# A change to a kernel

A Trainium2 kernel in raw Bass for eight cores. Each change is traced through the code before it is run; then its result is given, and at the end why.

## The inputs

From the reference program:

~~~python
kernel_name = 'mk_seq_preln_d1_jaxref_1024_ffd16d'
def setup_inputs(seed: int = 0):
    np.random.seed(seed)
    _w = jnp.asarray
    def _L0_attn_setup():
        import jax, jax.numpy as jnp
        import numpy as np
        HEADS = 16
        key = jax.random.key(seed)
        k1, k2, k3 = jax.random.split(key, 3)
        B, N, C = (4, 4096, 1024)
        x = jax.random.normal(k1, (B, N, C), dtype=jnp.float32)
        w_qkv = jax.random.normal(k2, (3 * C, C), dtype=jnp.float32) * C ** (-0.5)
        w_proj = jax.random.normal(k3, (C, C), dtype=jnp.float32) * C ** (-0.5)
        b_proj = jnp.zeros((C,), dtype=jnp.float32)
        return {'x': x, 'w_qkv': w_qkv, 'w_proj': w_proj, 'b_proj': b_proj}
    _L0_attn_in = _L0_attn_setup()
    def _L0_ffn_setup():
        import jax, jax.numpy as jnp
        import numpy as np
        B, S, D = (4, 2048, 1024)
        N_EXPERTS, EXPERT_SIZE = (16, 256)
        WIDTH = N_EXPERTS * EXPERT_SIZE
        key = jax.random.key(seed)
        k_x, k_w1, k_w2, k_g = jax.random.split(key, 4)
        x = jax.random.normal(k_x, (B, S, D), dtype=jnp.float32)
        w1 = jax.random.normal(k_w1, (D, WIDTH), dtype=jnp.float32) / np.sqrt(D).astype(np.float32)
        b1 = jnp.zeros((WIDTH,), dtype=jnp.float32)
        w2 = jax.random.normal(k_w2, (WIDTH, D), dtype=jnp.float32) / np.sqrt(WIDTH).astype(np.float32)
        b2 = jnp.zeros((D,), dtype=jnp.float32)
        return {'x': x, 'w1': w1, 'b1': b1, 'w2': w2, 'b2': b2}
    _L0_ffn_in = _L0_ffn_setup()
    _d = {
        "L0_attn_x": _L0_attn_in["x"],
        "L0_attn_w_qkv": _L0_attn_in["w_qkv"],
        "L0_attn_w_proj": _L0_attn_in["w_proj"],
        "L0_attn_b_proj": _L0_attn_in["b_proj"],
        "L0_ffn_w1": _L0_ffn_in["w1"],
        "L0_ffn_b1": _L0_ffn_in["b1"],
        "L0_ffn_w2": _L0_ffn_in["w2"],
        "L0_ffn_b2": _L0_ffn_in["b2"],
    }
    _x0 = _d["L0_attn_x"]
    _d["L0_attn_x"] = jax.random.normal(jax.random.fold_in(jax.random.key(seed), 1), (8, 4096, 1024), dtype=_x0.dtype)
    del _x0
    return _d
~~~

## The kernel

This version passes the check below. Parts that the changes do not touch are left out, as marked.

~~~python
import numpy as np
from contextlib import ExitStack
import concourse.bass as bass
import concourse.mybir as mybir
from concourse.bass_utils import run_bass_kernel_spmd
F32 = mybir.dt.float32
BF16 = mybir.dt.bfloat16
AF = mybir.ActivationFunctionType
ALU = mybir.AluOpType
B = 8
N = 4096
C = 1024
CK = C // 128
W = 4096
WK = W // 128
NB = 512
# ... lines 17 to 23 left out
KB = 1024
def gq(i, j):
    if i < 2:
        return 8 * i + j
    if i < 5:
        return 24 * i + j
    if i == 5:
        return (120, 121, 122, 123, 140, 181, 182, 183)[j]
    return 184 + j if i == 6 else 173 + j
def gkv(i, s, jt):
    if i == 0:
        return 16 + 4 * jt + s
    if i == 1:
        return 32 + 4 * s + jt
    if i < 5:
# ... lines 39 to 47 stand in the diff
    return (f + 1) // 4
def evicted_by_scalar(f):
    return f + 1 - (f + 1) // 4
def scaled_by_vector(b, c):
# ... lines 52 to 56 left out
NG = 192
NPRE = 2
def build_nc():
    nc = bass.Bass("TRN2", target_bir_lowering=False)
    xb_h = nc.dram_tensor("xb", [NBLK, 128, CK, NB], F32, kind="ExternalInput")
    wq_h = nc.dram_tensor("wq", [128, CK, C], F32, kind="ExternalInput")
    wkv_h = nc.dram_tensor("wkv", [4, 128, CK, 512], F32, kind="ExternalInput")
    wp_h = nc.dram_tensor("wp", [128, CK, C], F32, kind="ExternalInput")
# ... lines 65 to 67 left out
    w2_h = nc.dram_tensor("w2", [NQ, 128, QW, C], F32, kind="ExternalInput")
# ... lines 69 to 80 left out
    with st:
        def S(name):
            return st.enter_context(nc.semaphore(name))
        base = (nc.sbuf_base + 63) // 64 * 64
        def AT(name, shape, dt, off):
            return nc.alloc_sbuf_tensor_at(name, shape, dt, offset=base + off)
        O_W1 = 0
        O_WK = 64 * KB
        O_WV = 80 * KB
        O_WP = 96 * KB
        O_WQ = 112 * KB
        O_KV = 128 * KB
        O_XA = 144 * KB
        O_L0 = 160 * KB
        O_L1 = 168 * KB
        O_QO = 176 * KB
        O_T = 184 * KB
# ... lines 98 to 105 left out
        wq_sb = AT("wq_sb", [128, CK, C], BF16, O_WQ)
        kt = AT("kt", [128, NSUB, C], BF16, O_KV)
        vt = AT("vt", [128, NSUB, C], BF16, O_KV + 8 * KB)
        xa = AT("xa", [128, 2, CK, NB], BF16, O_XA)
        lnx0 = AT("lnx0", [128, CK, NB], BF16, O_L0)
        lnx1 = AT("lnx1", [128, CK, NB], BF16, O_L1)
        lnx7 = AT("lnx7", [128, CK, NB], BF16, O_XA + 8 * KB)
        lnx = [lnx0, lnx1, lnx0, lnx1, lnx0, lnx1, lnx0, lnx7]
        qpre = AT("qpre", [128, 2, 4, NB], BF16, O_W1)
        qlate = AT("qlate", [128, 3, 4, NB], BF16, O_WV)
        qout = AT("qout", [128, 2, 4, NB], BF16, O_QO)
        xsq = AT("xsq", [128, 2, NB], BF16, O_T)
        sumx = AT("sumx", [128, NB], F32, O_T + 2 * KB)
        sums = AT("sums", [128, NB], F32, O_T + 4 * KB)
        hl = AT("hl", [128, 4, NB], BF16, O_T + 6 * KB)
        hf = AT("hf", [128, 2, NB], BF16, O_T + 6 * KB)
        fold_a = AT("fold_a", [128, NB], F32, O_T + 8 * KB)
        var = AT("var", [128, NB], F32, O_T + 10 * KB)
        rstd = AT("rstd", [128, NB], F32, O_T + 12 * KB)
        tmp = [AT("tmp0", [128, NB], F32, O_T + 14 * KB), AT("tmp1", [128, NB], F32, O_D)]
        x0f = AT("x0f", [128, CK, NB], F32, O_W1)
        xc0 = AT("xc0", [128, CK, NB], BF16, O_W1 + 16 * KB)
        sqp = AT("sqp", [128, NPRE, CK, NB], BF16, O_W1 + 24 * KB)
# ... lines 129 to 134 stand in the diff
        w2_sb = [AT("w2_0", [128, QW, C], BF16, O_WK), AT("w2_1", [128, QW, C], BF16, O_WV),
                 AT("w2_2", [128, QW, C], BF16, O_WP), AT("w2_3", [128, QW, C], BF16, O_WQ)]
        m_raw = AT("m_raw", [128, CK, C], BF16, O_WK)
        m_sb = AT("m_sb", [128, CK, C], BF16, O_KV)
# ... lines 139 to 143 left out
        fold_b = AT("fold_b", [128, NB], F32, O_T + 2 * KB)
        tmp2v = AT("tmp2v", [128, NB], F32, O_T)
        tmp2p = AT("tmp2p", [128, NB], F32, O_T + 2 * KB)
        tmp2 = AT("tmp2", [128, 2, NB], F32, O_T + 4 * KB)
        ln2 = AT("ln2", [128, CK, NB], BF16, O_T + 8 * KB)
        dsum = AT("dsum", [128, NB], F32, O_KA)
        zt = AT("zt", [128, NB], F32, O_KA + 2 * KB)
        dhl = AT("dhl", [128, 2, NB], BF16, O_D)
        sumx2 = AT("sumx2", [128, NB], F32, O_KA)
        sums2 = AT("sums2", [128, NB], F32, O_KA + 2 * KB)
        var2 = AT("var2", [128, NB], F32, O_KA)
        rstd2 = AT("rstd2", [128, NB], F32, O_KA + 2 * KB)
# ... lines 156 to 165 left out
        PB = [st.enter_context(nc.psum_tensor(f"PB{k}", [128, 512], F32)) for k in range(8)]
        PSX = PB[6]
        PSS = PB[7]
        s_ones = S("s_ones")
        s_cst = S("s_cst")
        s_wq = [S(f"s_wq{k}") for k in range(CK)]
        s_wkv = [S(f"s_wkv{k}") for k in range(4)]
        s_w1 = S("s_w1")
        s_wp = S("s_wp")
        s_w2 = [S(f"s_w2_{k}") for k in range(NQ)]
# ... lines 176 to 181 stand in the diff
        s_xadd = S("s_xadd")
        s_shl = S("s_shl")
        s_fold = S("s_fold")
        s_fold2 = S("s_fold2")
        s_folded2 = S("s_folded2")
        s_mmst = S("s_mmst")
        s_msq = S("s_msq")
        s_rowv = S("s_rowv")
        s_rstd = S("s_rstd")
        s_rown = S("s_rown")
        s_pa1 = S("s_pa1")
        s_lnx = S("s_lnx")
        s_mmg = S("s_mmg")
        s_gev = S("s_gev")
# ... lines 196 to 243 left out
        def dve_then(inst):
            inst.then_inc(s_dve, 1)
            n_dve[0] += 1
            nc.vector.wait_ge(s_dve, n_dve[0])
        def act_then(inst):
# ... lines 249 to 254 stand in the diff
            return (None, tmp2[:, 0, :], None, tmp2[:, 1, :], None, tmp2p[:, :],
                    tmp2[:, 0, :], tmp2[:, 1, :])[c]
# ... lines 257 to 265 stand in the diff
                mm = T.matmul(PSS[:, :], onesA[:, :], sqp[:, i, c, :],
                              start=(c == 0), stop=(c == CK - 1))
                if c == CK - 1:
# ... lines 269 to 276 stand in the diff
                    T.matmul(PSS[:, :], onesA[:, :], hf[:, 1, :],
                             start=True, stop=True).then_inc(s_mmst, 1)
                    return
                T.matmul(PSX[:, :], onesA[:, :], hl[:, 0, :], start=True, stop=False)
                T.matmul(PSX[:, :], onesA[:, :], hl[:, 1, :], start=False, stop=True)
                T.matmul(PSS[:, :], onesA[:, :], hl[:, 2, :], start=True, stop=False)
                T.matmul(PSS[:, :], onesA[:, :], hl[:, 3, :],
                         start=False, stop=True).then_inc(s_mmst, 1)
            def q_first(i):
# ... lines 286 to 313 stand in the diff
                    T.wait_ge(s_lnx, 8 * i + 8)
                for jt in range(first, last):
                    g = gkv(i, s, jt)
# ... lines 317 to 323 stand in the diff
                                      start=(c == 0), stop=(c == CK - 1))
# ... lines 325 to 331 stand in the diff
                                  kt[:, s, p * 128:(p + 1) * 128],
                                  start=(n == 0 and p % 4 == 0),
                                  stop=(n == NT - 1 and p % 4 == 3), skip_group_check=True)
                mm.then_inc(s_mmctx, 1)
            def ksums():
                T.wait_ge(s_khl, 1)
                T.wait_ge(s_lnx, 8 * NBLK)
                for j in range(CK):
                    for k in range(2):
                        mm = T.matmul(PSX[:, j:j + 1], khl[:, k, j * 128:(j + 1) * 128],
# ... lines 342 to 369 left out
            def proj(b):
                for j in range(CK):
# ... lines 372 to 377 left out
                    for p in range(CK):
                        if j == 0:
                            T.wait_ge(s_qz, 8 * b + p + 1)
                        mm = T.matmul(PB[4 + j % 2][:, :], m_sb[:, p, j * 128:(j + 1) * 128],
                                      qz[:, p, :], start=(p == 0), stop=(p == CK - 1))
                    mm.then_inc(s_mmproj, 1)
            def stats2(b):
                T.wait_ge(s_shl2, b + 1)
                if b >= 1:
                    T.wait_ge(s_lnx2, 8 * b)
                    T.matmul(PSX[:, :], onesA[:, :], hf2[:, 0, :], start=True, stop=True)
# ... lines 389 to 391 left out
                T.matmul(PSX[:, :], onesA[:, :], hl2[:, 0, :], start=True, stop=False)
                T.matmul(PSX[:, :], onesA[:, :], hl2[:, 1, :], start=False, stop=True)
# ... lines 394 to 396 left out
            def ffn1_first():
                T.wait_ge(s_w1, 16 * 8)
                for c in range(CK):
# ... lines 400 to 406 stand in the diff
                            mm.then_inc(s_mmf1, 1)
            def ffn1(b, k, wl):
                n = WK * b + QW * k + wl
# ... lines 410 to 414 left out
                for c in range(CK):
                    if w == 0:
                        T.wait_ge(s_lnx2, 8 * b + c + 1)
                    mm = T.matmul(PB[n % 2][:, :], w1_sb[:, w // 4, c, (w % 4) * 128:(w % 4 + 1) * 128],
                                  ln2[:, c, :], start=(c == 0), stop=(c == CK - 1))
                mm.then_inc(s_mmf1, 1)
            def ffn2(b, k, d):
# ... lines 422 to 426 left out
                for wl in range(QW):
                    if d == 0:
                        T.wait_ge(s_hev, WK * b + QW * k + wl + 1)
                    mm = T.matmul(PB[2 + m % 2][:, :],
# ... lines 431 to 433 left out
            T.wait_ge(s_ones, 1)
            for c in range(CK):
                stats_tile(0, c)
# ... lines 437 to 442 stand in the diff
            for jt in range(4):
                for s in range(NSUB):
                    kvproj(0, s, jt, jt + 1)
                    if jt == 3 and s >= 1:
                        context(s - 1)
            for s in range(NSUB):
                kvproj(1, s, 0, 2)
                if s == 1:
                    stats(2)
                kvproj(1, s, 2, 4)
                context(NSUB + s - 1)
            for i in range(NPRE, NBLK):
# ... lines 455 to 457 left out
                elif i == 5:
                    for j in range(4):
                        qproj(5, j)
# ... lines 461 to 472 stand in the diff
                    kvproj(i, s, 3, 4)
                    context(NSUB * i + s - 1)
            qproj(7, 0)
# ... lines 476 to 495 left out
            for b in range(NBLK):
                nxt = b + 1
                for k in range(NQ):
                    for wl in range(QW):
                        if b == 0 and k == 0 and wl == 0:
                            ffn1_first()
                        elif b == 0 and k == 0 and wl < 4:
# ... lines 503 to 513 left out
        def scalar_program():
            A = nc.scalar
            def square_direct(i, c):
                if i == 0:
                    A.wait_ge(s_x0[c], 16)
# ... lines 519 to 524 stand in the diff
                if c == 0:
                    A.wait_ge(s_xa[i % 2], 16 * (i // 2))
                if c >= 2:
                    A.wait_ge(s_sadd, 7 * n + max(1, c - 2))
                elif n >= 1:
                    A.wait_ge(s_sadd, 7 * n - 1 + c)
                A.activation(xsq[:, c % 2, :], xa[:, i % 2, c, :], AF.Square).then_inc(s_sqp, 1)
            def fold_sums(i):
                n = i - NPRE
                A.wait_ge(s_xadd, 7 * n + 7)
                A.wait_ge(s_mmst, i)
                A.activation(fold_a[0:64, :], sumx[64:128, :], AF.Copy)
                A.wait_ge(s_sadd, 7 * n + 7)
                A.activation(fold_a[64:128, :], sums[0:64, :], AF.Copy).then_inc(s_fold, 1)
            def fold_sums2(b):
                A.wait_ge(s_xadd2, 7 * b + 7)
                A.activation(fold_b[0:64, :], sumx2[64:128, :], AF.Copy)
                A.wait_ge(s_sadd2, 8 * b + 8)
# ... lines 543 to 563 stand in the diff
                else:
                    if i >= 2 and j % 4 == 0:
                        A.wait_ge(s_qst[hf], 16 * (i - 1))
                    dst = qout[:, hf, j % 4, :]
                A.activation(dst, PB[gbank(g)][:, :], AF.Relu).then_inc(s_gev, 1)
            def evict_kv(i, s, jt):
                g = gkv(i, s, jt)
                n = NSUB * i + s
                A.wait_ge(s_mmg, g + 1)
                if jt == 0 and n >= NSUB:
                    A.wait_ge(s_mmctx, n - NSUB + 1)
                    A.wait_ge(s_kacc, n - NSUB + 1)
                if jt < 2:
                    A.activation(kt[:, s, jt * 512:(jt + 1) * 512], PB[gbank(g)][:, :],
                                 AF.Relu).then_inc(s_gev, 1)
                else:
                    A.activation(vt[:, s, (jt - 2) * 512:(jt - 1) * 512], PB[gbank(g)][:, :],
                                 AF.Copy).then_inc(s_gev, 1)
            def context_out():
                A.wait_ge(s_mmctx, NT)
                A.wait_ge(s_khl, 1)
                for q in range(2):
                    pv = PB[4 + q][:, :].rearrange("p (a b) -> p a b", b=128)
                    A.activation(ctxbd[0:64, 4 * q:4 * q + 4, 0:64], pv[0:64, :, 0:64], AF.Copy)
                    last = A.activation(ctxbd[64:128, 4 * q:4 * q + 4, 64:128],
                                        pv[64:128, :, 64:128], AF.Copy)
                last.then_inc(s_ctxe, 1)
            def evict_fold(f):
                A.wait_ge(s_mmfold, f + 1)
                A.activation(m_raw[:, f // 2, (f % 2) * 512:(f % 2 + 1) * 512],
                             PB[4 + f % 4][:, :], AF.Copy).then_inc(s_meva, 1)
            def zrecip(b):
# ... lines 596 to 600 left out
                A.activation(zt[:, :], PB[4][:, :], AF.Ln, bias=epsZ[:, 0:1]).then_inc(s_zln, 1)
                A.wait_ge(s_zln, b + 1)
                A.activation(zt[:, :], zt[:, :], AF.Exp, scale=-1.0).then_inc(s_z, 1)
            def square2(b, j):
# ... lines 605 to 607 left out
                A.activation(sq2[:, :], x1[b % 2][:, j, :], AF.Square).then_inc(s_sq2, 1)
            def rows2(b):
                A.wait_ge(s_mmst2, b + 1)
                A.activation(var2[:, :], PSX[:, :], AF.Square, scale=1.0 / C).then_inc(s_msq2, 1)
                A.wait_ge(s_rowv2, b + 1)
                act_then(A.activation(var2[:, :], var2[:, :], AF.Ln, bias=epsA[:, 0:1]))
                A.activation(rstd2[:, :], var2[:, :], AF.Exp, scale=-0.5).then_inc(s_rstd2, 1)
            def evict_h(b, k, wl):
# ... lines 616 to 620 left out
                A.activation(h[:, wl, :], PB[bank][:, :], AF.Relu,
                             bias=b1c[:, QW * k + wl:QW * k + wl + 1]).then_inc(s_hev, 1)
            A.wait_ge(s_ones, 1)
            A.activation(warm[:, :], epsA[:, :], AF.Ln)
            for c in range(CK):
                square_direct(0, c)
            rows(0)
# ... lines 628 to 639 stand in the diff
                    if jt == 3:
                        square(2, 2 * s)
                        square(2, 2 * s + 1)
            for s in range(NSUB):
                for jt in range(4):
                    evict_kv(1, s, jt)
                    if s == 0 and jt == 0:
                        fold_sums(2)
                    if s == 1 and jt == 1:
                        rows(2)
            for i in range(NPRE, NBLK):
                if i < 5:
                    for j in range(CK):
                        evict_q(i, j)
                        square(i + 1, j)
                elif i == 5:
                    for j in range(4):
                        evict_q(5, j)
                        square(6, j)
                elif i == 6:
                    evict_q(5, 4)
                    square(7, 5)
                    square(7, 6)
                for s in range(NSUB):
                    for jt in range(4):
# ... lines 665 to 672 stand in the diff
                            if jt < 2:
                                square(7, jt)
                            elif jt == 2:
                                square(7, 2)
# ... lines 677 to 679 left out
                        if i == 6 and s == 0 and jt == 0:
                            square(7, 7)
                        if i == 5 and s == 1 and jt == 2:
                            rows(6)
                        if i == 6 and s == 1 and jt == 1:
                            rows(7)
            evict_q(7, 0)
            context_out()
            evict_q(7, 1)
            for r in range(4):
# ... lines 690 to 692 left out
                evict_q(7, 2 + r)
# ... lines 694 to 696 left out
            evict_q(5, 5)
            evict_q(5, 6)
            evict_q(5, 7)
            evict_q(6, 0)
            for j in range(CK):
                square2(0, j)
            for j in range(1, 4):
                evict_q(6, j)
            rows2(0)
            for j in range(4, CK):
                evict_q(6, j)
            for b in range(NBLK):
                nxt = b + 1
                for k in range(NQ):
# ... lines 711 to 714 left out
                    if k == 2 and nxt < NBLK:
                        for j in range(CK):
                            square2(nxt, j)
                        fold_sums2(nxt)
# ... lines 719 to 731 stand in the diff
                for c in range(1, CK):
                    if c == 1:
                        V.tensor_tensor(sumx[:, :], xa[:, i % 2, 0, :], xa[:, i % 2, 1, :],
                                        ALU.add).then_inc(s_xadd, 1)
                        V.wait_ge(s_sqp, 8 * i + 2)
                        V.tensor_tensor(sums[:, :], xsq[:, 0, :], xsq[:, 1, :],
                                        ALU.add).then_inc(s_sadd, 1)
                        continue
                    V.wait_ge(s_xadd, 7 * n + c - 1)
                    V.tensor_tensor(sumx[:, :], sumx[:, :], xa[:, i % 2, c, :],
                                    ALU.add).then_inc(s_xadd, 1)
                    V.wait_ge(s_sqp, 8 * i + c + 1)
                    V.wait_ge(s_sadd, 7 * n + c - 1)
                    V.tensor_tensor(sums[:, :], sums[:, :], xsq[:, c % 2, :],
                                    ALU.add).then_inc(s_sadd, 1)
                V.wait_ge(s_xadd, 7 * n + 7)
                V.wait_ge(s_sadd, 7 * n + 7)
                V.wait_ge(s_mmst, i)
                if folded(i):
                    V.wait_ge(s_fold, n + 1)
                    V.tensor_tensor(sumx[0:64, :], sumx[0:64, :], fold_a[0:64, :], ALU.add)
                    dve_then(V.tensor_tensor(sums[64:128, :], sums[64:128, :], fold_a[64:128, :],
                                             ALU.add))
                    V.tensor_copy(hf[0:64, 0, :], sumx[0:64, :])
                    dve_then(V.tensor_copy(hf[64:128, 1, :], sums[64:128, :]))
                    V.tensor_tensor(hf[64:128, 0, :], sumx[0:64, :], hf[0:64, 0, :], ALU.subtract)
# ... lines 758 to 793 stand in the diff
                                ALU.mult).then_inc(s_pa1, 1)
            def apply(i):
                V.wait_ge(s_rown, i + 1)
                V.wait_ge(s_mmg, gkv(i - 2, 3, 3) + 1)
                scale(i, 0)
                for c in range(CK):
                    if c + 1 < CK:
                        scale(i, c + 1)
                    V.wait_ge(s_pa1, 8 * i + c + 1)
                    V.tensor_tensor(lnx[i][:, c, :], tmp[c % 2][:, :], PSX[:, :],
                                    ALU.add).then_inc(s_lnx, 1)
            def ksum_split():
                V.wait_ge(s_lnx, 8 * NBLK)
# ... lines 807 to 809 left out
                dve_then(V.tensor_copy(khl[:, 0, :].rearrange("p (j a) -> p j a", j=CK), kp))
# ... lines 811 to 813 left out
            def ksum_out():
                V.wait_ge(s_mmD, 1)
                V.tensor_copy(kperm[:, :], PSX[:, 0:CK]).then_inc(s_D, 1)
            def evict_fold(f):
                V.wait_ge(s_mmfold, f + 1)
                V.tensor_copy(m_raw[:, f // 2, (f % 2) * 512:(f % 2 + 1) * 512],
                              PB[4 + f % 4][:, :]).then_inc(s_mevd, 1)
            def den_sum(b, j):
                if j == 0:
# ... lines 823 to 825 left out
                    V.tensor_scalar(dsum[:, :], qz[:, 0, :], kperm[:, 0:1], None,
                                    ALU.mult).then_inc(s_dsum, 1)
                else:
                    V.wait_ge(s_dsum, 8 * b + j)
                    V.scalar_tensor_tensor(dsum[:, :], qz[:, j, :], kperm[:, j:j + 1], dsum[:, :],
                                           ALU.mult, ALU.add).then_inc(s_dsum, 1)
# ... lines 832 to 837 left out
            def qscale(b, p):
                if p == 0:
                    V.wait_ge(s_z, b + 1)
                V.tensor_tensor(qz[:, p, :], qz[:, p, :], zt[:, :], ALU.mult).then_inc(s_qz, 1)
            def sadd2(b, j):
# ... lines 843 to 845 left out
                else:
                    V.wait_ge(s_sadd2, 8 * b + j)
                    V.tensor_tensor(sums2[:, :], sums2[:, :], sq2[:, :],
                                    ALU.add).then_inc(s_sadd2, 1)
            def residual(b):
# ... lines 851 to 853 left out
                for j in range(CK):
# ... lines 855 to 857 left out
                    V.scalar_tensor_tensor(xb[:, j, :], PB[4 + j % 2][:, :], bprojc[:, j:j + 1],
                                           xb[:, j, :], ALU.add, ALU.add).then_inc(s_x1, 1)
                    if j >= 1:
                        sadd2(b, j - 1)
            def fold_add2(b):
# ... lines 863 to 866 left out
                V.tensor_tensor(sums2[64:128, :], sums2[64:128, :], fold_b[64:128, :],
                                ALU.add).then_inc(s_folded2, 1)
# ... lines 869 to 887 left out
            def row_var2(b):
                V.wait_ge(s_msq2, b + 1)
                V.scalar_tensor_tensor(var2[:, :], PSS[:, :], 1.0 / C, var2[:, :],
                                       ALU.mult, ALU.subtract).then_inc(s_rowv2, 1)
            def row_shift2(b):
                V.wait_ge(s_rstd2, b + 1)
                V.scalar_tensor_tensor(PSX[:, :], PSX[:, :], -1.0 / C, rstd2[:, :],
                                       ALU.mult, ALU.mult).then_inc(s_rown2, 1)
            def scale2(c):
# ... lines 897 to 900 left out
                V.tensor_tensor(tmp2v[:, :], x1[0][:, c, :], rstd2[:, :],
                                ALU.mult).then_inc(s_pmv, 1)
            def shift2(b, c):
# ... lines 904 to 913 left out
                V.tensor_tensor(ln2[:, c, :], src, PSX[:, :], ALU.add).then_inc(s_lnx2, 1)
            def output(b, k, d):
# ... lines 916 to 918 left out
                if k == 0:
                    V.scalar_tensor_tensor(xb[:, d, :], PB[2 + m % 2][:, :], b2c[:, d:d + 1],
                                           xb[:, d, :], ALU.add, ALU.add).then_inc(s_oev, 1)
                else:
                    V.wait_ge(s_oev, m - 7)
                    V.tensor_tensor(xb[:, d, :], xb[:, d, :], PB[2 + m % 2][:, :],
                                    ALU.add).then_inc(s_oev, 1)
            V.memset(onesA[:, :], 1.0)
            V.memset(bones[:, :], 0.0)
# ... lines 928 to 941 stand in the diff
            for r in range(4):
                den_sum(0, 2 * r)
                den_sum(0, 2 * r + 1)
# ... lines 945 to 992 left out
        def gpsimd_program():
            G = nc.gpsimd
            def background(n):
                if n < 8:
                    G.dma_start(w1_sb[:, n, :, :], w1_d[n, :, :, :]).then_inc(s_w1, 16)
                else:
                    k = n - 8
                    G.dma_start(wp_sb[:, 4 * k:4 * k + 4, :],
# ... lines 1001 to 1007 stand in the diff
                    G.wait_ge(s_kacc, n)
                    G.tensor_tensor(kacc[:, :], kacc[:, :], kt[:, s, :],
                                    ALU.add).then_inc(s_kacc, 1)
            def xsum2(b):
                xb = x1[b % 2]
                G.wait_ge(s_qz, 8 * b + 8)
                G.wait_ge(s_x1, 8 * b + 2)
                G.tensor_tensor(sumx2[:, :], xb[:, 0, :], xb[:, 1, :],
                                ALU.add).then_inc(s_xadd2, 1)
                for j in range(2, CK):
                    G.wait_ge(s_x1, 8 * b + j + 1)
                    G.wait_ge(s_xadd2, 7 * b + j - 1)
                    G.tensor_tensor(sumx2[:, :], sumx2[:, :], xb[:, j, :],
                                    ALU.add).then_inc(s_xadd2, 1)
            def scale2(b, c):
                if scaled_by_vector(b, c):
                    return
                if c <= 1:
                    G.wait_ge(s_rstd2, b + 1)
                if c < 2 or b == 0:
                    G.wait_ge(s_mmst2, b + 1)
                if b == 0 and c >= 6:
                    G.wait_ge(s_lnx2, (2, 4)[c - 6])
                elif b >= 1 and c >= 2:
                    G.wait_ge(s_lnx2, 8 * b + c - 1)
                G.tensor_tensor(scaled(b, c), x1[b % 2][:, c, :], rstd2[:, :],
                                ALU.mult).then_inc(s_pm, 1)
# ... lines 1035 to 1043 stand in the diff
            for i in range(NBLK):
                if i + 2 < NBLK:
                    if i >= 1:
                        G.wait_ge(s_lnx, 8 * (i + 1))
                    if i == 1:
                        G.wait_ge(s_qpre[0], 16)
                        G.wait_ge(s_qpre[1], 16)
                    G.dma_start(xa[:, i % 2, :, :], xb_d[i + 2, :, :, :]).then_inc(s_xa[i % 2], 16)
# ... lines 1052 to 1056 left out
            G.wait_ge(s_m, 16 * CK)
            G.dma_start(w2_sb[0][:, :, :], w2_d[0, :, :, :]).then_inc(s_w2[0], 16)
            G.dma_start(w2_sb[2][:, :, :], w2_d[2, :, :, :]).then_inc(s_w2[2], 16)
# ... lines 1060 to 1062 left out
            for k in range(3):
                G.wait_ge(s_qlate[k], 16)
            G.dma_start(w2_sb[1][:, :, :], w2_d[1, :, :, :]).then_inc(s_w2[1], 16)
            G.wait_ge(s_mmg, NG)
            G.wait_ge(s_q, 32)
            G.dma_start(w2_sb[3][:, :, :], w2_d[3, :, :, :]).then_inc(s_w2[3], 16)
            for b in range(1, NBLK):
                xsum2(b)
                for c in range(CK):
                    scale2(b, c)
# ... lines 1073 to 1079 stand in the diff
                    src, done = qlate[:, 2 * i + hf - 13, :, :], s_qlate[2 * i + hf - 13]
                else:
                    src, done = qout[:, hf, :, :], s_qst[hf]
                Y.dma_start(qsc_d[i, :, 4 * hf:4 * hf + 4, :], src).then_inc(done, 16)
            def load_q(b):
                if b == 1:
                    Y.wait_ge(s_qpre[0], 16)
                    Y.wait_ge(s_qpre[1], 16)
                elif b < 6:
                    Y.wait_ge(s_qst[0], 16 * max(b, 1))
                    Y.wait_ge(s_qst[1], 16 * max(b, 1))
                elif b == 6:
                    Y.wait_ge(s_qst[0], 16 * 6)
                    Y.wait_ge(s_qlate[0], 16)
                else:
                    Y.wait_ge(s_qlate[1], 16)
                    Y.wait_ge(s_qlate[2], 16)
                Y.dma_start(qz[:, :, :], qsc_d[b, :, :, :]).then_inc(s_q, 16)
            def move_m(p):
                Y.wait_ge(s_meva, evicted_by_scalar(2 * p + 1))
                if 2 * p + 1 >= 3:
                    Y.wait_ge(s_mevd, evicted_by_vector(2 * p + 1))
                if p == 0:
                    Y.wait_ge(s_kacc, NT)
                Y.dma_start(m_sb[16 * p:16 * (p + 1), :, :], m_raw[:, p, :]).then_inc(s_m, 16)
            def load_x(b):
                Y.dma_start(x1[b % 2][:, :, :],
# ... lines 1107 to 1112 stand in the diff
            for k in range(16):
                Y.dma_start(bones[8 * k:8 * k + 8, 8 * k:8 * k + 8],
                            onesA[8 * k:8 * k + 8, 0:8]).then_inc(s_bones, 16)
            for i in range(5):
# ... lines 1117 to 1119 left out
            Y.wait_ge(s_lnx, 8 * NBLK)
            load_q(0)
            Y.dma_start(x1[0][:, 0:4, :], xb_d[0, :, 0:4, :]).then_inc(s_xb[0], 16)
            for p in range(CK):
                move_m(p)
            Y.wait_ge(s_mmg, gq(7, 7) + 1)
            for k in range(2):
                Y.dma_start(x1[0][:, 4 + 2 * k:6 + 2 * k, :],
                            xb_d[0, :, 4 + 2 * k:6 + 2 * k, :]).then_inc(s_xb_hi[k], 16)
            store_q(7, 0)
            store_q(7, 1)
# ... lines 1131 to 1137 stand in the diff
                if b + 1 < NBLK:
                    Y.wait_ge(s_lnx2, 8 * (b + 1))
                    load_q(b + 1)
                if b == 0:
                    load_x(1)
                for hf in range(4):
                    if b == NBLK - 1 and hf == 3:
                        for d in (6, 7):
                            Y.wait_ge(s_oev, WK * b + 3 * QW + d + 1)
                            Y.dma_start(outb_d[b, :, d, :],
                                        x1[b % 2][:, d, :]).then_inc(s_ost[b % 2], 16)
                        continue
                    Y.wait_ge(s_oev, WK * b + 3 * QW + 2 * hf + 2)
                    Y.dma_start(outb_d[b, :, 2 * hf:2 * hf + 2, :],
                                x1[b % 2][:, 2 * hf:2 * hf + 2, :]).then_inc(s_ost[b % 2], 16)
                if b + 2 < NBLK:
                    Y.wait_ge(s_ost[b % 2], 64 * (b // 2 + 1))
                    load_x(b + 2)
            Y.wait_ge(s_ost[0], 64 * NBLK // 2)
            Y.wait_ge(s_ost[1], 64 * NBLK // 2 + 16)
# ... lines 1158 to 1200 left out
~~~

## The check

Each version is built for the chip and then run in the instruction-level simulator with its race detector on. The run must end, and the outputs must be finite and agree with the reference within bounds. A version can fail by a data race, a semaphore race, a deadlock, NaN or inf, wrong values, a read of memory that it has not written, or a refusal by the build. The simulator fills memory that was never written with NaN and refuses most reads of bytes that still belong to an earlier tile.

## Change 1, to the kernel above

~~~diff
--- before.py
+++ after.py
@@ -39,9 +39,9 @@
         return 24 * i + 8 + 4 * s + jt
     return (124, 141, 157)[i - 5] + 4 * s + jt
 def gbank(g):
-    return g % 8 if g < 16 else g % 4
-def gfree(g):
-    return g - 7 if g < 20 else g - 3
+    return g % 6 if g < 16 else g % 4
+def gprev(g):
+    return g - 6 if g < 16 else g - 4
 def fold_by_vector(f):
     return f % 4 == 3
 def evicted_by_vector(f):
@@ -129,6 +129,9 @@
         tmpp = AT("tmpp", [128, 3, NB], F32, O_W1 + 40 * KB)
         nm0 = AT("nm0", [128, NB], F32, O_W1 + 46 * KB)
         x1f = AT("x1f", [128, CK, NB], F32, O_W1 + 48 * KB)
+        xm = AT("xm", [128, 2, CK, NB], BF16, O_WP)
+        rstd1 = AT("rstd1", [128, NB], F32, O_W1 + 16 * KB)
+        nm1 = AT("nm1", [128, NB], F32, O_W1 + 18 * KB)
         kacc = AT("kacc", [128, C], F32, O_KA)
         khl = AT("khl", [128, 2, C], BF16, O_T + 8 * KB)
         ctxbd = AT("ctxbd", [128, CK, 128], BF16, O_T + 12 * KB)
@@ -176,6 +179,10 @@
         s_x0 = [S(f"s_x0_{k}") for k in range(CK)]
         s_x1f = [S(f"s_x1f_{k}") for k in range(CK)]
         s_cast = S("s_cast")
+        s_cast1 = S("s_cast1")
+        s_xm = S("s_xm")
+        s_qev = S("s_qev")
+        s_hi7 = S("s_hi7")
         s_xa = [S("s_xa0"), S("s_xa1")]
         s_sqp = S("s_sqp")
         s_sadd = S("s_sadd")
@@ -249,6 +256,11 @@
             inst.then_inc(s_act, 1)
             n_act[0] += 1
             nc.scalar.wait_ge(s_act, n_act[0])
+        def wait_evicted(engine, g):
+            if g < 16:
+                engine.wait_ge(s_qev, g + 1)
+            else:
+                engine.wait_ge(s_gev, g - 15)
         def scaled(b, c):
             if b >= 1:
                 return tmp2[:, c % 2, :]
@@ -257,9 +269,12 @@
         def tensor_program():
             T = nc.tensor
             def stats_tile(i, c):
-                if i >= 1:
-                    T.wait_ge(s_rown, i)
-                T.wait_ge(s_cast, 8 * i + c + 1)
+                if i == 0:
+                    T.wait_ge(s_cast, c + 1)
+                else:
+                    T.wait_ge(s_rown, 1)
+                    T.wait_ge(s_xm, CK)
+                    T.wait_ge(s_cast1, c + 1)
                 T.matmul(PSX[:, :], onesA[:, :], xc0[:, c, :] if i == 0 else xa[:, 1, c, :],
                          start=(c == 0), stop=(c == CK - 1))
                 T.wait_ge(s_sqp, 8 * i + c + 1)
@@ -269,8 +284,6 @@
                     mm.then_inc(s_mmst, 1)
             def stats(i):
                 T.wait_ge(s_shl, i - NPRE + 1)
-                if i == NPRE:
-                    T.wait_ge(s_gev, 16)
                 T.wait_ge(s_lnx, 8 * i)
                 if folded(i):
                     T.matmul(PSX[:, :], onesA[:, :], hf[:, 0, :], start=True, stop=True)
@@ -286,28 +299,23 @@
                 for c in range(CK):
                     if i == 0:
                         T.wait_ge(s_wq[c], 16)
-                    T.wait_ge(s_lnx, 8 * i + c + 1)
+                    T.wait_ge(s_xm, 8 * i + c + 1)
                     for j in range(6):
                         g = gq(i, j)
                         if c == 0 and i == 1:
-                            T.wait_ge(s_gev, gfree(g))
+                            wait_evicted(T, gprev(g))
                         mm = T.matmul(PB[gbank(g)][:, :], wq_sb[:, c, j * 128:(j + 1) * 128],
-                                      lnx[i][:, c, :], start=(c == 0), stop=(c == CK - 1))
+                                      xm[:, i, c, :], start=(c == 0), stop=(c == CK - 1))
                         if c == CK - 1:
                             mm.then_inc(s_mmg, 1)
-                    if i == 0 and 1 <= c < 5:
-                        stats_tile(1, 2 * c - 2)
-                        stats_tile(1, 2 * c - 1)
             def qproj(i, j):
                 g = gq(i, j)
-                T.wait_ge(s_lnx, 8 * i + 8)
-                if i == 0:
-                    T.wait_ge(s_rown, 2)
-                else:
-                    T.wait_ge(s_gev, gfree(g))
+                T.wait_ge(s_xm if i < NPRE else s_lnx, 8 * i + 8)
+                wait_evicted(T, gprev(g))
                 for c in range(CK):
                     mm = T.matmul(PB[gbank(g)][:, :], wq_sb[:, c, j * 128:(j + 1) * 128],
-                                  lnx[i][:, c, :], start=(c == 0), stop=(c == CK - 1))
+                                  xm[:, i, c, :] if i < NPRE else lnx[i][:, c, :],
+                                  start=(c == 0), stop=(c == CK - 1))
                 mm.then_inc(s_mmg, 1)
             def kvproj(i, s, first, last):
                 if s == 0 and first == 0:
@@ -317,7 +325,7 @@
                     wkv = wk_sb if jt < 2 else wv_sb
                     if i == 0 and s == 0:
                         T.wait_ge(s_wkv[jt], 16)
-                    T.wait_ge(s_gev, gfree(g))
+                    wait_evicted(T, gprev(g))
                     for c in range(CK):
                         mm = T.matmul(PB[gbank(g)][:, :], lnx[i][:, c, s * 128:(s + 1) * 128],
                                       wkv[:, jt % 2, c, :],
@@ -325,7 +333,9 @@
                     mm.then_inc(s_mmg, 1)
             def context(n):
                 i, s = n // NSUB, n % NSUB
-                T.wait_ge(s_gev, gkv(i, s, 3) + 1)
+                if n == 0:
+                    wait_evicted(T, 15)
+                wait_evicted(T, gkv(i, s, 3))
                 for p in range(CK):
                     mm = T.matmul(PB[4 + p // 4][:, (p % 4) * 128:(p % 4 + 1) * 128],
                                   vt[:, s, p * 128:(p + 1) * 128],
@@ -400,7 +410,7 @@
                     T.wait_ge(s_lnx2, c + 1)
                     for w in range(4):
                         if c == 0:
-                            T.wait_ge(s_gev, NG - 3 + w)
+                            T.wait_ge(s_gev, NG - 19 + w)
                         mm = T.matmul(PB[w][:, :], w1_sb[:, w // 4, c, (w % 4) * 128:(w % 4 + 1) * 128],
                                       ln2[:, c, :], start=(c == 0), stop=(c == CK - 1))
                         if c == CK - 1:
@@ -437,6 +447,8 @@
             q_first(0)
             qproj(0, 6)
             qproj(0, 7)
+            for c in range(CK):
+                stats_tile(1, c)
             q_first(1)
             qproj(1, 6)
             qproj(1, 7)
@@ -461,12 +473,9 @@
                 elif i == 6:
                     qproj(5, 4)
                 for s in range(NSUB):
-                    kvproj(i, s, 0, 1)
-                    if i < 5 and s == 1:
+                    kvproj(i, s, 0, 2)
+                    if (i < 5 or i == 6) and s == 1:
                         stats(i + 1)
-                    kvproj(i, s, 1, 2)
-                    if i == 6 and s == 1:
-                        stats(7)
                     kvproj(i, s, 2, 3)
                     if i == 5 and s == 1:
                         stats(6)
@@ -519,6 +528,7 @@
                     A.activation(sqp[:, 0, c, :], x0f[:, c, :], AF.Square).then_inc(s_sqp, 1)
                 else:
                     A.wait_ge(s_x1f[c], 16)
+                    A.activation(xa[:, 1, c, :], x1f[:, c, :], AF.Copy).then_inc(s_cast1, 1)
                     A.activation(sqp[:, 1, c, :], x1f[:, c, :], AF.Square).then_inc(s_sqp, 1)
             def square(i, c):
                 n = i - NPRE
@@ -543,21 +553,27 @@
                 A.activation(fold_b[64:128, :], sums2[0:64, :], AF.Copy).then_inc(s_fold2, 1)
             def rows(i):
                 A.wait_ge(s_mmst, i + 1)
-                if i >= 1:
+                if i == 1:
+                    A.wait_ge(s_rstd, 1)
+                if i >= NPRE:
                     A.wait_ge(s_lnx, 8 * i)
                 A.activation(var[:, :], PSX[:, :], AF.Square, scale=1.0 / C).then_inc(s_msq, 1)
                 A.wait_ge(s_rowv, i + 1)
                 act_then(A.activation(var[:, :], var[:, :], AF.Ln, bias=epsA[:, 0:1]))
-                A.activation(rstd[:, :], var[:, :], AF.Exp, scale=-0.5).then_inc(s_rstd, 1)
+                A.activation(rstd1[:, :] if i == 1 else rstd[:, :], var[:, :], AF.Exp,
+                             scale=-0.5).then_inc(s_rstd, 1)
+            def split_hi7():
+                n = 7 - NPRE
+                A.wait_ge(s_mmst, 7)
+                A.wait_ge(s_xadd, 7 * n + 7)
+                A.activation(hl[:, 0, :], sumx[:, :], AF.Copy)
+                A.wait_ge(s_sadd, 7 * n + 7)
+                A.activation(hl[:, 2, :], sums[:, :], AF.Copy).then_inc(s_hi7, 1)
             def evict_q(i, j):
                 g = gq(i, j)
                 hf = j // 4
                 A.wait_ge(s_mmg, g + 1)
-                if i == 1:
-                    if j == 0:
-                        A.wait_ge(s_lnx, 8)
-                    dst = qpre[:, hf, j % 4, :]
-                elif 2 * i + hf >= 13:
+                if 2 * i + hf >= 13:
                     if (i, j) == (7, 0):
                         A.wait_ge(s_mmg, gkv(7, 3, 3) + 1)
                     dst = qlate[:, 2 * i + hf - 13, j % 4, :]
@@ -628,12 +644,6 @@
             for c in range(CK):
                 square_direct(1, c)
             rows(1)
-            for j in range(6):
-                evict_q(0, j)
-            evict_q(0, 6)
-            evict_q(0, 7)
-            for j in range(CK):
-                evict_q(1, j)
             for jt in range(4):
                 for s in range(NSUB):
                     evict_kv(0, s, jt)
@@ -665,8 +675,10 @@
                         evict_kv(i, s, jt)
                         if i < 5 and s == 0 and jt == 0:
                             fold_sums(i + 1)
-                        if i < 5 and s == 1 and jt == 0:
+                        if i < 5 and s == 1 and jt == 1:
                             rows(i + 1)
+                        if i == 6 and s == 1 and jt == 0:
+                            split_hi7()
                         if i == 5 and s == 0:
                             square(6, 4 + jt)
                         if i == 5 and s == 3:
@@ -719,13 +731,27 @@
                         rows2(nxt)
         def vector_program():
             V = nc.vector
-            def cast(i, c):
-                if i == 0:
-                    V.wait_ge(s_x0[c], 16)
-                    V.tensor_copy(xc0[:, c, :], x0f[:, c, :]).then_inc(s_cast, 1)
-                else:
-                    V.wait_ge(s_x1f[c], 16)
-                    V.tensor_copy(xa[:, 1, c, :], x1f[:, c, :]).then_inc(s_cast, 1)
+            def cast(c):
+                V.wait_ge(s_x0[c], 16)
+                V.tensor_copy(xc0[:, c, :], x0f[:, c, :]).then_inc(s_cast, 1)
+            def center(i, c):
+                V.wait_ge((s_x0 if i == 0 else s_x1f)[c], 16)
+                if c == 0:
+                    V.wait_ge(s_mmst, i + 1)
+                V.scalar_tensor_tensor(xm[:, i, c, :], PSX[:, :], -1.0 / C,
+                                       x0f[:, c, :] if i == 0 else x1f[:, c, :],
+                                       ALU.mult, ALU.add).then_inc(s_xm, 1)
+            def evict_q(i, j):
+                g = gq(i, j)
+                V.wait_ge(s_mmg, g + 1)
+                if j == 0:
+                    V.wait_ge(s_rstd, i + 1)
+                    if i == 1:
+                        V.wait_ge(s_lnx, CK)
+                        V.wait_ge(s_xm, CK)
+                V.scalar_tensor_tensor((qout if i == 0 else qpre)[:, j // 4, j % 4, :],
+                                       PB[gbank(g)][:, :], 0.0, rstd[:, :] if i == 0 else rstd1[:, :],
+                                       ALU.max, ALU.mult).then_inc(s_qev, 1)
             def sums_of(i):
                 n = i - NPRE
                 V.wait_ge(s_xa[i % 2], 16 * (i // 2))
@@ -758,36 +784,50 @@
                     V.tensor_tensor(hf[0:64, 1, :], sums[64:128, :], hf[64:128, 1, :],
                                     ALU.subtract).then_inc(s_shl, 1)
                     return
-                V.tensor_copy(hl[:, 0, :], sumx[:, :])
-                dve_then(V.tensor_copy(hl[:, 2, :], sums[:, :]))
+                if i == 7:
+                    V.wait_ge(s_hi7, 1)
+                else:
+                    V.tensor_copy(hl[:, 0, :], sumx[:, :])
+                    dve_then(V.tensor_copy(hl[:, 2, :], sums[:, :]))
                 V.tensor_tensor(hl[:, 1, :], sumx[:, :], hl[:, 0, :], ALU.subtract)
                 V.tensor_tensor(hl[:, 3, :], sums[:, :], hl[:, 2, :],
                                 ALU.subtract).then_inc(s_shl, 1)
-            def rows(i):
+            def row_var(i):
                 V.wait_ge(s_msq, i + 1)
                 V.scalar_tensor_tensor(var[:, :], PSS[:, :], 1.0 / C, var[:, :],
                                        ALU.mult, ALU.subtract).then_inc(s_rowv, 1)
+            def row_shift(i):
+                dst = (nm0[:, :], nm1[:, :])[i] if i < NPRE else PSX[:, :]
                 V.wait_ge(s_rstd, i + 1)
-                V.scalar_tensor_tensor(nm0[:, :] if i < NPRE else PSX[:, :], PSX[:, :], -1.0 / C,
-                                       rstd[:, :], ALU.mult, ALU.mult).then_inc(s_rown, 1)
+                V.scalar_tensor_tensor(dst, PSX[:, :], -1.0 / C,
+                                       rstd1[:, :] if i == 1 else rstd[:, :],
+                                       ALU.mult, ALU.mult).then_inc(s_rown, 1)
             def scale_direct(i, c):
                 if c >= 3 or i >= 1:
                     V.wait_ge(s_lnx, 8 * i + c - 2)
                 V.tensor_tensor(tmpp[:, c % 3, :], x0f[:, c, :] if i == 0 else x1f[:, c, :],
-                                rstd[:, :], ALU.mult).then_inc(s_pa1, 1)
+                                rstd[:, :] if i == 0 else rstd1[:, :],
+                                ALU.mult).then_inc(s_pa1, 1)
             def shift_direct(i, c):
                 V.wait_ge(s_pa1, 8 * i + c + 1)
-                V.tensor_tensor(lnx[i][:, c, :], tmpp[:, c % 3, :], nm0[:, :],
+                V.tensor_tensor(lnx[i][:, c, :], tmpp[:, c % 3, :],
+                                nm0[:, :] if i == 0 else nm1[:, :],
                                 ALU.add).then_inc(s_lnx, 1)
-            def apply_direct(i):
-                scale_direct(i, 0)
-                V.wait_ge(s_rown, i + 1)
-                for c in range(CK):
+            def apply_direct(i, first, last):
+                if first == 0:
+                    scale_direct(i, 0)
+                    V.wait_ge(s_rown, i + 1)
+                for c in range(first, last):
                     if c + 1 < CK:
                         scale_direct(i, c + 1)
                     shift_direct(i, c)
-                    if i == 0:
-                        cast(1, c)
+            def center_and_rows(i):
+                for c in range(CK):
+                    center(i, c)
+                    if c == 1:
+                        row_var(i)
+                    if c == 5:
+                        row_shift(i)
             def scale(i, c):
                 V.wait_ge(s_lnx, 8 * i + c - 1)
                 V.tensor_tensor(tmp[c % 2][:, :], xa[:, i % 2, c, :], rstd[:, :],
@@ -928,14 +968,24 @@
             V.memset(epsZ[:, :], EPS_Z)
             V.memset(epsA[:, :], EPS_LN).then_inc(s_ones, 1)
             for c in range(CK):
-                cast(0, c)
-            rows(0)
-            apply_direct(0)
-            rows(1)
-            apply_direct(1)
+                cast(c)
+            center_and_rows(0)
+            apply_direct(0, 0, 4)
+            for j in range(6):
+                evict_q(0, j)
+            apply_direct(0, 4, 5)
+            evict_q(0, 6)
+            apply_direct(0, 5, 6)
+            evict_q(0, 7)
+            center_and_rows(1)
+            apply_direct(0, 6, CK)
+            for j in range(CK):
+                evict_q(1, j)
+            apply_direct(1, 0, CK)
             for i in range(NPRE, NBLK):
                 sums_of(i)
-                rows(i)
+                row_var(i)
+                row_shift(i)
                 apply(i)
             ksum_split()
             ksum_out()
@@ -1001,7 +1051,7 @@
                                 wp_d[:, 4 * k:4 * k + 4, :]).then_inc(s_wp, 16)
             def ksum(n):
                 i, s = n // NSUB, n % NSUB
-                G.wait_ge(s_gev, gkv(i, s, 1) + 1)
+                wait_evicted(G, gkv(i, s, 1))
                 if n == 0:
                     G.tensor_copy(kacc[:, :], kt[:, s, :]).then_inc(s_kacc, 1)
                 else:
@@ -1035,9 +1085,10 @@
             G.dma_start(bprojc[:, :], bprojc_h.ap()).then_inc(s_cst, 16)
             G.dma_start(b1c[:, :], b1c_h.ap()).then_inc(s_cst, 16)
             G.dma_start(b2c[:, :], b2c_h.ap()).then_inc(s_cst, 16)
-            G.wait_ge(s_x1f[0], 16)
+            G.wait_ge(s_x0[5], 16)
             for c in range(CK):
                 G.dma_start(wq_sb[:, c, :], wq_d[:, c, :]).then_inc(s_wq[c], 16)
+            G.wait_ge(s_x1f[5], 16)
             for jt in range(4):
                 G.dma_start((wk_sb if jt < 2 else wv_sb)[:, jt % 2, :, :],
                             wkv_d[jt, :, :, :]).then_inc(s_wkv[jt], 16)
@@ -1073,7 +1124,7 @@
         def sync_program():
             Y = nc.sync
             def store_q(i, hf):
-                Y.wait_ge(s_gev, gq(i, 4 * hf + 3) + 1)
+                wait_evicted(Y, gq(i, 4 * hf + 3))
                 if i == 1:
                     src, done = qpre[:, hf, :, :], s_qpre[hf]
                 elif 2 * i + hf >= 13:
@@ -1107,6 +1158,7 @@
                             xb_d[b, :, :, :]).then_inc(s_xb[b % 2], 16)
             for c in range(CK):
                 Y.dma_start(x0f[:, c, :], xb_d[0, :, c, :]).then_inc(s_x0[c], 16)
+            Y.wait_ge(s_wq[5], 16)
             for c in range(CK):
                 Y.dma_start(x1f[:, c, :], xb_d[1, :, c, :]).then_inc(s_x1f[c], 16)
             Y.wait_ge(s_ones, 1)
@@ -1131,7 +1183,7 @@
             store_q(5, 1)
             store_q(6, 0)
             store_q(6, 1)
-            Y.wait_ge(s_gev, NG)
+            Y.wait_ge(s_gev, NG - 16)
             Y.wait_ge(s_qst[0], 16 * 6)
             Y.wait_ge(s_qst[1], 16 * 5)
             for b in range(NBLK):
~~~

### Trace

1. Hunks in order.
- `gbank` becomes `g % 6` for g<16; `gfree` becomes `gprev`.
- New buffers: `xm` (O_WP, 16 KB), `rstd1` (O_W1+16 KB), `nm1` (O_W1+18 KB).
- New semaphores `s_cast1`, `s_xm`, `s_qev`, `s_hi7`; `wait_evicted` uses `s_qev` for g<16, else `s_gev >= g-15`.
- `stats_tile`: new waits. `stats` drops `s_gev >= 16`.
- `q_first`/`qproj` read `xm` for i<2; `qproj`, `kvproj`, `context` use `wait_evicted`; `ffn1_first` constant shifted by 16.
- `stats_tile(1, c)` moves after `qproj(0, 7)`; `stats(i+1)` moves after jt=1.
- ScalarE: casts x1f into `xa[:, 1]`, writes `rstd1`, gains `split_hi7`, loses Q evictions of blocks 0 and 1; `rows(i+1)` moves to jt==1.
- VectorE: `center`, `evict_q`, `row_var`/`row_shift`, new order.
- GpSimd and Sync: DMA start waits, shifted `s_gev` counts.

2. Counts. `s_gev` loses 16 increments: old `g+1` becomes `g-15`, `NG-16` and `NG-19+w` agree. For g>=20 `gprev` gives `s_gev >= g-19`, the old `g-3` less 16. Any further `s_gev` waits stand in lines left out.

3. Banks, g<20. `q_first(0)`: g=0..5, banks 0..5. g=6, 7: banks 0, 1, waiting `s_qev` 1, 2. g=8..13: banks 2,3,4,5,0,1, `gprev` 2..7, the last users. g=14, 15: banks 2, 3, `gprev` 8, 9. g=16: bank 0, `gprev` 12 (bank 0). g=17: bank 1, 13. g=18: bank 2, 14. g=19: bank 3, 15. Banks 4, 5 (g=10, 11) are freed for `context(0)` by `wait_evicted(T, 15)`. Each reuse has its wait.

4. Deadlock at start? SP loads x0; GpSimd waits `s_x0[5]`, loads wq; SP waits `s_wq[5]`, loads x1f; GpSimd waits `s_x1f[5]`. A chain, no cycle. `center_and_rows(0)` needs only `s_mmst` 1 and `rows(0)`. `evict_q(0, j)` needs `q_first(0)`, which needs `s_xm` 8, already issued. `stats_tile(1)` needs `s_rown` 1, `s_xm` 8, `s_cast1`; all precede `center_and_rows(1)`. `q_first(1)` needs `s_xm` 16 and `s_qev` 8, both before `evict_q(1, j)`. `split_hi7` waits `s_xadd`/`s_sadd` 42, raised in `sums_of(7)` before its `s_hi7` wait; `square(7, 7)` comes at s==0. `stats(7)` precedes `kvproj(6, 1, 2, 3)`, whose `gprev` eviction is (s=0, jt=2), earlier than `rows(7)`. No cycle.

5. Aliases. `rstd1` covers O_W1+16..18 KB, which is `xc0[:, 0:2]`; `nm1` covers `xc0[:, 2:4]`. `xc0` is read by `stats_tile(0)`; `rows(1)` waits `s_mmst >= 2`, later than those matmuls, which the Trainium skill (PSUM — Partial Sum Buffer) says complete in program order. `nm1` follows `s_rstd >= 2`. Closed. `qpre` overlays `x0f[:, 0:4]`; `evict_q(1, 0)` waits `s_lnx >= 8` and `s_xm >= 8`, after the VectorE readers; ScalarE's squares of x0f are behind `s_mmg` through `s_sqp`. `xm` sits on O_WP; `background` is called in lines 1052 to 1056, left out.

6. `var` on ScalarE. `rows(1)` writes `var` after `A.wait_ge(s_rstd, 1)`, the completion of block 0's Exp that read it. Ordered.

7. PSX/PSS overwrite by block 1. `stats_tile(1)` waits `s_rown >= 1` (`row_shift(0)`, after `s_rstd`, so after the Square and `row_var(0)`) and `s_xm >= 8`. All block-0 readers are finished. `stats(2)` waits `s_lnx >= 16`, after `s_rown` 2; TensorE has waited `s_xm` 16 in `qproj(1, 6)`.

8. Concurrent PSX reads: are ScalarE and VectorE kept apart on bank 6? ScalarE `rows(0)`: `A.wait_ge(s_mmst, 1)`, then `A.activation(var, PSX, AF.Square)`, raising `s_msq`. VectorE `center(0, 0)`: `V.wait_ge(s_x0[0], 16)`, `V.wait_ge(s_mmst, 1)`, then `scalar_tensor_tensor(xm[:, 0, 0, :], PSX[:, :], ...)`. Both read all 128 partitions of PB[6] and are released by the same increment. The first `V.wait_ge(s_msq, 1)` is in `row_var(0)`, issued only after `center(0, 1)`. So `center(0, 0)` and `center(0, 1)` are unordered with the Square, and nothing makes ScalarE wait on `s_xm`. The old code read PSX on VectorE only after `s_msq` and `s_rstd`. The Trainium skill (PSUM — Partial Sum Buffer) states that two engines on one bank and quadrant at once collide, a ScalarE read against a VectorE read included, with wrong data for the readers. The pair recurs for i=1 at `s_mmst >= 2`. `center(i, 2..7)` come after the `s_msq` wait and are safe. This is a PSUM bank conflict, opened by the new `center`.

9. `rstd` reuse. `evict_q(0, j)` reads `rstd` on VectorE; `scale_direct(0, 7)` too. `rows(2)` rewrites it after `s_lnx >= 16`, which covers `scale_direct` through `s_pa1`; the evictions are covered through TensorE's `s_qev` waits and `s_mmst >= 3`.

10. `apply_direct(1, 0, CK)`: `scale_direct(1, 0)` waits `s_lnx >= 6`, reads `rstd1`, already awaited in `row_shift(1)`. `tmpp` slot 0 was last read by `shift_direct(0, 6)`, count 7; the `s_lnx >= 8` wait in `evict_q(1, 0)` covers it.

11. `xa[:, 1]`. ScalarE writes it; `stats_tile(1)` reads after `s_cast1`. The GpSimd DMA at i==1 waits `s_lnx >= 16`, behind `s_mmst` 2. Ordered.

12. `split_hi7`. `hl[:, 0]` and `hl[:, 2]` span O_T+6..7 and 8..9 KB, over `hf` and `fold_a`. `s_mmst >= 7` frees `hf`; `fold_a`'s VectorE readers precede `s_shl` and so `s_mmst`. The `hl[:, 0]` copy has no increment of its own and leans on the later one, as `fold_sums` does; completion order on ScalarE the Trainium skill does not say, so this stays a minor doubt, met much later.

13. Values. `max(q, 0) * rstd` of the centred input equals relu of the normalised projection since rstd>0; rstd is per token along the free dimension, equal on all partitions. Each new operation has at most one PSUM input, and `rstd1`, `nm1`, `xm` are written before reading.

14. Weighing. Counts, banks, aliases and values close. The open fault is step 8: ScalarE's Square and `center(0, 0)` start on bank 6 from the same `s_mmst` increment with no order between them, at the first statistics of the run. It is read against read, so the detector must treat it as a bank conflict to report it; a pass remains possible. The forecast is a PSUM bank conflict reported as a data race.

Verdict before the run: it fails with a data race (chance of passing: 40 in 100).

### Result

The version failed with a data race.

~~~text
PsumBankConflict: PSUM bank conflict (core 0): DVE READ(PB6) and the earlier Activation READ(PB6) both use PSUM bank 6, partitions 0-31, and nothing orders them: the earlier instruction is Activation instruction #10 and engine DVE is only synchronized with Activation instructions through #9.
Prior Instruction I-8019 : ACT Activation out=[dt.float32@var_63_set:[[512, 128], [1, 512]]] in=[dt.float32@PB6_set:[[512, 128], [1, 512]], 0, 0.0009765625, 0] func=ActivationFunctionType.Square  update:S[s_msq]++1
Current Instruction I-9542 : DVE TensorScalarPtr out=[dt.bfloat16@xm_73_set:[[8192, 128], [1, 512]]] in=[dt.float32@PB6_set:[[512, 128], [1, 512]], -0.0009765625, dt.float32@x0f_67_set:[[4096, 128], [1, 512]]] op0=AluOpType.mult reverse0=False op1=AluOpType.add reverse1=False apply_transpose=False is_tensor_scalar_addr=False is_scalar_tensor_tensor=True is_tensor_tensor_scan=False negate_second_output=False  update:S[s_xm]++1
~~~

## Trying a fix

Step 8 found this. Activation instruction #10 is the Square on PB6, updating `s_msq`; the DVE read, updating `s_xm`, is `center`, released by `V.wait_ge(s_mmst, i + 1)`. The repair tried here waits for `s_msq`, at `c == 0`, for both blocks.

~~~diff
--- before.py
+++ after.py
@@ -738,5 +738,5 @@
                 V.wait_ge((s_x0 if i == 0 else s_x1f)[c], 16)
                 if c == 0:
-                    V.wait_ge(s_mmst, i + 1)
+                    V.wait_ge(s_msq, i + 1)
                 V.scalar_tensor_tensor(xm[:, i, c, :], PSX[:, :], -1.0 / C,
                                        x0f[:, c, :] if i == 0 else x1f[:, c, :],
~~~

The Square waits for `s_mmst` and raises `s_msq`, so the new wait orders `center` after both the matmuls and the Square. No cycle appears: `rows(1)` needs only `s_mmst` 2 and `s_rstd` 1, both independent of `center(1, 0)`. The counts are unchanged. The main risk is a second fault hidden by this early stop, in the overlays on `O_W1` and `O_WP` or in left-out waits. The printed orders close, so a pass is likelier. Chance of passing: 82 in 100.

The patched version passed the check.

The run confirms the forecast for the patch as a whole; the patched version was not run on a chip. One sentence before the run was too wide: `rows(1)` as a whole also waits for `s_rowv` 2, which `row_var(1)` raises after `center(1, 0)` and `center(1, 1)`. Only its Square needs no more than `s_mmst` 2 and `s_rstd` 1. There is still no cycle, since the Square raises `s_msq` before ScalarE waits for `s_rowv`. The patch cures the fault: in blocks 0 and 1 the first two `center` calls now follow the Square's read. It gives up only their overlap with that Square, which one bank does not allow. `V.wait_ge(s_msq, i + 1)` in `row_var` is now already met for i<2 and could go there, though no run tested that.

## Why change 1 failed

The rule that decides comes from the Trainium skill (PSUM — Partial Sum Buffer): two engines may not use one bank and quadrant at once, read against read included. The Square stands in the passing kernel as well. There VectorE's `rows` read `PSX` only after `s_msq` and `s_rstd`. By the same page a chip would be harmed if the two reads overlap: status 1004 and mostly wrong data for the readers (not run).

The trace in hindsight. Step 8 decided it. The result settles step 14's doubt: the checker reports a read against a read as a bank conflict. The recurrence at `s_mmst >= 2` is not in the message; the repair removes it too, since the new wait counts `i + 1`. Step 12's doubt about `split_hi7` concerns lines that the patched version keeps, so the checker accepts them, which settles nothing for the chip. Step 2 (further `s_gev` waits) and step 5 (`background` against `xm` on O_WP) rested on left-out lines.

To carry over. When a change adds an access, read or write, to a PSUM bank and quadrant that another engine also uses, check that semaphore waits, directly or through a chain, order one access after the completion of the other; a shared wait on the matmul's increment releases both together.
